# A change to a kernel

A Trainium2 kernel in raw Bass. Each change is traced through the code before it is run; then its result is given, and at the end why.

## The inputs

The reference program's inputs, by name, type and shape:

~~~text
x: float32 [8, 512, 256]
ctx_1024: float32 [8, 64, 256]
mask_BxS2_bf1: bool [8, 64]
mask_Bx1x1xS2_ff1: float32 [8, 1, 1, 64]
mask_SxS2_ik1: int32 [512, 64]
g_xattn: float32 [4]
g_ffn: float32 [4]
L0_xattn_Wq: float32 [256, 256]
L0_xattn_bq: float32 [256]
L0_xattn_Wkv: float32 [256, 512]
L0_xattn_bkv: float32 [512]
L0_xattn_Wo: float32 [256, 256]
L0_xattn_bo: float32 [256]
L0_ffn_gamma_light: float32 [256]
L0_ffn_wq_light: float32 [256, 512]
L0_ffn_wkv_light: float32 [256, 1024]
L0_ffn_wo_light: float32 [512, 256]
L0_ffn_q_routing_token: float32 [256]
L0_ffn_kv_routing_token: float32 [256]
L0_ffn_gamma_heavy: float32 [256]
L0_ffn_wq_heavy: float32 [256, 512]
L0_ffn_wkv_heavy: float32 [1024, 256]
L0_ffn_wo_heavy: float32 [512, 256]
L1_xattn_Wq: float32 [256, 256]
L1_xattn_bq: float32 [256]
L1_xattn_Wk: float32 [256, 256]
L1_xattn_bk: float32 [256]
L1_xattn_Wv: float32 [256, 256]
L1_xattn_bv: float32 [256]
L1_xattn_Wo: float32 [256, 256]
L1_xattn_bo: float32 [256]
L1_ffn_ln_gamma: float32 [256]
L1_ffn_ln_beta: float32 [256]
L1_ffn_fc1_q: int32 [256, 1024]
L1_ffn_fc1_scales: float32 [2, 1024]
L1_ffn_fc1_bias: float32 [1024]
L1_ffn_fc2_q: int32 [1024, 256]
L1_ffn_fc2_scales: float32 [8, 256]
L1_ffn_fc2_bias: float32 [256]
L2_xattn_Wq: float32 [256, 256]
L2_xattn_bq: float32 [256]
L2_xattn_Wk: float32 [256, 256]
L2_xattn_bk: float32 [256]
L2_xattn_Wv: float32 [256, 256]
L2_xattn_bv: float32 [256]
L2_ffn_wf: float32 [256, 256]
L2_ffn_uf: float32 [256, 256]
L2_ffn_bf: float32 [256]
L2_ffn_wi: float32 [256, 256]
L2_ffn_ui: float32 [256, 256]
L2_ffn_bi: float32 [256]
L2_ffn_wc: float32 [256, 256]
L2_ffn_uc: float32 [256, 256]
L2_ffn_bc: float32 [256]
L2_ffn_wo: float32 [256, 256]
L2_ffn_uo: float32 [256, 256]
L2_ffn_bo: float32 [256]
L2_ffn_in_c: float32 [256]
L3_xattn_w_q: float32 [256, 256]
L3_xattn_b_q: float32 [256]
L3_xattn_w_k: float32 [256, 256]
L3_xattn_b_k: float32 [256]
L3_xattn_w_v: float32 [256, 256]
L3_xattn_b_v: float32 [256]
L3_xattn_w_o: float32 [256, 256]
L3_xattn_b_o: float32 [256]
L3_ffn_gate_w: float32 [8, 256]
L3_ffn_rms_w: float32 [256]
L3_ffn_W1: float32 [8, 704, 256]
L3_ffn_W2: float32 [8, 704, 256]
L3_ffn_W3: float32 [8, 256, 704]
~~~

## The kernel

This version passes the check below. Parts that the changes do not touch are left out, as marked.

~~~python
from contextlib import ExitStack
from math import exp
import concourse.bass as bass
from concourse import mybir
import numpy as np
F32 = mybir.dt.float32
BF16 = mybir.dt.bfloat16
I32 = mybir.dt.int32
U8 = mybir.dt.uint8
ALU = mybir.AluOpType
ACT = mybir.ActivationFunctionType
AX_X = mybir.AxisListType.X
P = 128
B, S, D = 8, 512, 256
TB = S // P
NT = B * TB
KD = D // P
# ... lines 18 to 25 left out
STAGES = ["L0_xattn", "L0_ffn", "L1_xattn", "L1_ffn", "L2_xattn", "L2_ffn", "L3_xattn", "L3_ffn"]
# ... lines 27 to 37 left out
def shape_constants():
# ... lines 39 to 42 left out
    half = np.arange(2)
    for name, scale in (("of_head8", 64 ** -0.5), ("of_head4", 0.25)):
        out[name] = ((row[:, None] // HD) == half[None, :]).astype(f) * f(scale)
# ... lines 46 to 65 left out
    out["expert"] = np.broadcast_to(np.arange(8, dtype=f)[None, :], (P, 8)).copy()
    out["before"] = (q[:, None] < q[None, :]).astype(f)
    out["ones"] = np.ones((P, P), f)
    out["batch_slot"] = np.broadcast_to((q[:NT] // TB * 256).astype(f)[None, :], (P, NT)).copy()
    out["token"] = (np.arange(TB)[None, :] * P + p[:, None]).astype(f)
    out["region"] = np.broadcast_to((np.arange(NE) * (B * S + P)).astype(f)[None, :], (P, NE)).copy()
    out["slot_start"] = np.broadcast_to(P * np.arange(MOE_TILES, dtype=f)[None, :], (P, MOE_TILES)).copy()
    return out
ROTARY = ("cos_q", "sin_q", "cos_k", "sin_k")
OF_A_STAGE = ROTARY + ("earlier", "of_head8", "of_head4", "minus_max", "sums", "sums_of_tile")
# ... lines 76 to 113 left out
    def mark(self, ins):
        ins.then_inc(self.sem, 1)
        self.k += 1
# ... lines 117 to 126 left out
def flamingo_kernel(nc, T, out, stages):
    ctx = ExitStack()
    with ctx:
# ... lines 130 to 165 left out
        PS = ctx.enter_context(nc.psum_tensor("PS", [P, 8, 512], F32))
# ... lines 167 to 177 left out
        x_updated = sem("x_updated")
# ... lines 179 to 186 left out
        for k, name in enumerate(stages):
# ... lines 188 to 192 left out
            half = STAGES.index(name) % 2
            s.w = Carver(mem, half * W_N, (half + 1) * W_N)
            s.a = Carver(mem, 2 * W_N, 2 * W_N + A_N)
            s.mem = mem
            s.x_before = NT * k
# ... lines 198 to 215 left out
        def dve_layernorm(dve, order, s, i, last_read=None):
# ... lines 217 to 247 left out
        def stage_start(eng, s):
            if s.entered:
                return
            if not s.handed:
                eng.wait_ge(x_updated, s.x_before)
# ... lines 253 to 275 left out
        env.LN_MARKS, env.PS, env.act_copy_xnT, env.const = LN_MARKS, PS, act_copy_xnT, const
# ... lines 277 to 280 left out
        env.x_updated, env.xn, env.xnT, env.zeros_ready = x_updated, xn, xnT, zeros_ready
# ... lines 282 to 291 left out
        def _(sp):
            for k, s in enumerate(plans):
                if k > 0:
                    sp.wait_ge(x_updated, NT * k)
# ... lines 296 to 335 left out
        def _(act):
# ... lines 337 to 340 left out
            act.dma_start(tg[:, 0:4], T["g_xattn"].rearrange("(a n) -> a n", a=1).broadcast_to([P, 4])).then_inc(gates_loaded, 16)
            act.dma_start(tg[:, 4:8], T["g_ffn"].rearrange("(a n) -> a n", a=1).broadcast_to([P, 4])).then_inc(gates_loaded, 16)
# ... lines 343 to 377 left out
def plan_xattn(s, T, sem, small):
# ... lines 379 to 390 left out
    if s.rope:
        s.rotary = {n: take(w) for n, w in zip(ROTARY, (S, S, SC, SC))}
        s.first_loads += [(s.rotary[n], T["table_" + n]) for n in ("cos_k", "sin_k")]
    if s.masked:
        s.mask, s.mask_of_key = take(B * SC), take(B)
        mask = T["mask_L0" if s.rope else "mask_L1"].rearrange("a (b s) -> a b s", s=SC)
        s.mask_u8 = s.mask[:, 0:B * SC // 4].bitcast(U8)
        s.mask_of_key_u8 = s.mask_of_key[:, 0:B // 4].bitcast(U8)
        s.first_loads.append((s.mask_u8 if s.rope else s.mask, mask.rearrange("a b s -> a (b s)").broadcast_to([P, B * SC])))
        s.first_loads.append((s.mask_of_key_u8 if s.rope else s.mask_of_key, T["mask_of_key_L0" if s.rope else "mask_of_key_L1"]))
    s.loads += [weight(s.wq, "wq"), (s.bq, n["bq"])]
    if s.rope:
        s.loads += [(s.rotary[n], T["table_" + n]) for n in ("cos_q", "sin_q")]
    s.loads += [weight(s.wv, "wv"), (s.bv, T[f"{s.name}_bv"].broadcast_to([P, D])),
                (minus_max, T["table_minus_max"]),
                (s.sums, T["table_sums"]),
                (s.sums_of_tile.rearrange("p t n -> p (t n)"), T["table_sums_of_tile"]), weight(s.wo, "wo"), (s.bo, T[f"{s.name}_bo"].broadcast_to([P, D]))]
    s.kT = take(KD, B * SC)
    s.vbd = take(B, D)
    s.max = take(G, 2 * KD * TB)
    s.max_rest = take(G, 2 * KD * TB)
    s.max_parts = take(S // 2).bitcast(BF16)
    s.maxT = take(S).bitcast(BF16).rearrange("p (b n) -> p b n", b=2)
    take = s.a.take
    s.kbd = take(B, KD, P)
    s.qT = take(3, KD, S)
    s.gbo = take(D)
    s.mean_var, s.var_eps, s.rstd = take(NT, 2), take(NT), take(NT)
    s.probsT = take(KD, 4, S)
    s.o = take(2, KD, S)
    s.recip, s.recip_few = take(S), s.w.take(P)
    s.recip_end = s.a.at
    if L == "L1":
        s.a.at = s.previous.back_end
    if s.masked:
        s.keep = take(B * SC)
        s.bias_of_key = take(B)
        s.mask_row = take(B * SC // 2).bitcast(BF16)
        s.ones_row = take(P // 2).bitcast(BF16)
    if s.rope:
        s.raw, s.rot2 = take(KD, S), take(KD, S)
    s.handed = s.previous if L != "L0" else None
    s.stats_in_turn = {0: (2,), 1: (3, 4), 2: (5, 6, 7)} if L == "L3" else {0: (2, 3, 4), 1: (5, 6), 2: (7,)}
# ... lines 434 to 440 stand in the diff
    s.turns = B + 4 if s.front else B + 2
    s.units = plan_units(s, T, sem, small) if L == "L0" else None
    s.recips = T["recips"]
    s.sync_program = units_sync if s.units else recips_sync
    s.pe, s.act, s.dve, s.pool = xattn_pe, xattn_act, xattn_dve, xattn_pool
def turn_of(s, n):
    return n < B, 0 <= n - 1 < B, 0 <= n - 2 < B, s.front and 0 <= n - 3 < B, s.front and 0 <= n - 4 < B
def wait_for(eng, sem, value):
    if not (isinstance(value, int) and value <= 0):
        eng.wait_ge(sem, value)
def all_turns(eng, turn, order=None, marks=0):
    turn(0, 0, first=True)
    with eng.Fori(0, (B - 2) // 2) as j:
        if order is not None:
            order.turn(j, 2 * marks)
        turn(2 * j + 1, 1)
        turn(2 * j + 2, 0)
    if order is not None:
        order.end((B - 2) // 2)
    turn(B - 1, 1, ahead=False)
    turn(B, 0, ahead=False, drain=True)
BANK_O, BANK_DEN, BANK_M = 4, 5, 6
def routing_bank(b):
    return 0 if b >= B - 2 else BANK_M
def logits_bank(b):
    return 2 if b >= B - 2 else BANK_M
def max_part(s, part):
    n = 2 * KD * TB
    return s.max_parts.rearrange("p (g n) -> p g n", g=G)[:, :, part * n:(part + 1) * n]
def split_max(eng, order, s, b):
    eng.wait_ge(s.sems["max_ready"], 2 * (b + 1))
    order.mark(eng.tensor_copy(max_part(s, 0), s.max))
    order.settle()
    order.mark(eng.tensor_tensor(s.max_rest, s.max, max_part(s, 0), ALU.subtract))
    order.settle()
    order.mark(eng.tensor_copy(max_part(s, 1), s.max_rest))
    order.settle()
    eng.tensor_tensor(max_part(s, 2), s.max_rest, max_part(s, 1), ALU.subtract).then_inc(s.sems["max_split"], 1)
def spread_recips(sp, s, b, f):
# ... lines 480 to 485 left out
    sp.dma_start(s.recip, few.broadcast_to([NH // KD, HD, S])).then_inc(s.sems["recip_spread"], 16)
def fetch_partners(sp, s, b):
    sp.wait_ge(s.sems["q_ready"], KD * (b + 1))
    for even in range(2):
        sp.dma_start(s.rot2[even:P:2], s.raw[1 - even:P:2]).then_inc(s.sems["partners"], 16)
# ... lines 491 to 502 left out
def xattn_pe(pe, e, s):
    PS, nc = e.PS, e.nc
    pe.wait_ge(s.keys_loaded, 16 * len(s.first_loads))
    for f in range(KD):
# ... lines 507 to 509 left out
        last.then_inc(s.sems["k_psum"], 1)
# ... lines 511 to 513 left out
    if s.rope:
        pe.wait_ge(s.sems["k_ready"], KD)
        for f in range(KD):
            nc.tensor.matmul(PS[:, f, :], e.const("swap"), s.kT[:, f, :], start=True, stop=True)\
                .then_inc(s.sems["swap_psum"], 1)
    def token_values(p):
        wait_for(pe, s.sems["v_ready"], 2 * (p - 1))
# ... lines 521 to 524 left out
        last.then_inc(s.sems["v_psum"], 1)
# ... lines 526 to 531 left out
    def query(b, f):
# ... lines 533 to 536 left out
        last.then_inc(s.sems["q_psum"], 1)
    def first_partners(f):
        pe.wait_ge(s.sems["q_ready"], f + 1)
        nc.tensor.matmul(PS[:, BANK_M + f, :], e.const("swap"), s.raw[:, f, :], start=True, stop=True)\
            .then_inc(s.sems["swap_psum"], 1)
    def scores(b, f):
        if f == 0:
            pe.wait_ge(s.sems["q_roped"] if s.rope else s.sems["q_ready"], b + 1 if s.rope else KD * (b + 1))
# ... lines 545 to 547 left out
        qT = s.qT[:, b % 3, f, :]
        if s.masked:
            for g in range(G):
                row = s.mask_row[g * GR:g * GR + 1, :].rearrange("a (o b s) -> a o b s", o=1, s=SC)[:, :, s.of_turn[b]:s.of_turn[b] + 1, :]
                nc.tensor.matmul(PS[:, g, :], s.ones_row[g * GR:g * GR + 1, :],
                                 row.rearrange("a o b s -> a (o b) s").broadcast_to([1, HH, SC]), start=True, stop=False)
        for t in range(TB):
            for g in range(G):
                r = slice(g * GR, (g + 1) * GR)
                out = PS[:, g, :].rearrange("p (h t k) -> p h t k", h=2, t=TB)[:, :, t, :]
                last = nc.tensor.matmul(out, qT[r, t * P:(t + 1) * P], s.kbd[r, s.of_turn[b], f, :].rearrange("p (h k) -> p h k", h=2),
                                        start=not s.masked, stop=not s.masked or t == TB - 1)
        last.then_inc(s.sems["scores"], 1)
    def turn_max(b):
        pe.wait_ge(s.sems["max_split"], b + 1)
        if b == 0:
            pe.wait_ge(s.sems["v_ready"], B)
# ... lines 565 to 571 left out
    def scores_of_keys(b, f, after):
        pe.wait_ge(s.sems["maxT_ready"], b + 1)
        pe.wait_ge(s.sems["max_ready"], after)
        for g in range(G):
            r = slice(g * GR, (g + 1) * GR)
            nc.tensor.matmul(PS[:, g, :], s.kbd[r, s.of_turn[b], f, :], s.qT[r, b % 3, f, :], start=True, stop=False)
# ... lines 578 to 581 left out
    def values(b, f):
        if b == 0 and f == 0:
            pe.wait_ge(s.sems["v_ready"], B)
# ... lines 585 to 641 left out
        nc.tensor.matmul(out, e.const("before"), m.picked[:, TB * NE:(2 * TB + 1) * NE], start=True, stop=False)
# ... lines 643 to 651 left out
    pe.wait_ge(s.sems["keys"], 1)
    for n in range(B + 1 if s.front else s.turns):
        now, before, old, route, place = turn_of(s, n)
# ... lines 655 to 670 left out
        if n + 1 < B:
            if s.rope and n == 0:
                pe.wait_ge(s.sems["swap_read"], KD)
            else:
                pe.wait_ge(s.sems["q_ready"], KD * (n + 1))
            wait_for(pe, e.x_updated, s.x_before + TB * (n - 2) if n > 2 else 0)
# ... lines 677 to 691 left out
        def banks_free():
            if n + 1 < B:
                pe.wait_ge(s.sems["q_ready"], KD * (n + 2))
            else:
                wait_for(pe, e.x_updated, s.x_before + TB * min(n - 2, B) if n > 2 else 0)
# ... lines 697 to 719 left out
    if s.front:
        values(B - 1, 1)
        denominators(B - 1, 1)
        pe.wait_ge(e.x_updated, s.x_before + TB * (B - 1))
# ... lines 724 to 736 left out
def plan_units(s, T, sem, small):
    u = Names()
    u.token = s.w.take(D)
    s.loads.append((u.token, T["L0_ffn_q_routing_token"].broadcast_to([P, D])))
# ... lines 741 to 743 left out
    u.rnorm, u.scale, u.norm, u.shift, u.raw, u.dots = (c.take(NT) for _ in range(6))
# ... lines 745 to 747 left out
    u.sems = {n: sem(f"{s.name}_unit_{n}") for n in ("summed", "mean", "squared", "scaled", "ready", "product", "dot", "dots")}
# ... lines 749 to 764 left out
def sum_of_products(act, e, u, b):
    for t in range(TB):
        act.wait_ge(u.sems["product"], b + 1)
        tile = u.unit[:, b % 2, t, :]
        e.nc.scalar.activation(tile, tile, ACT.Copy, accum_out=u.raw[:, b * TB + t:b * TB + t + 1]).then_inc(u.sems["dot"], 1)
def product(pool, e, u, b):
    pool.wait_ge(u.stored[b % 2], 16 * (b // 2 + 1))
    tiles = u.unit[:, b % 2, :, :]
    e.nc.gpsimd.tensor_tensor(tiles, tiles, u.token.rearrange("p (o d) -> p o d", o=1).broadcast_to([P, TB, D]), ALU.mult)\
        .then_inc(u.sems["product"], 1)
def dots(pool, e, u, b):
    c = slice(b * TB, (b + 1) * TB)
    pool.wait_ge(u.sems["dot"], TB * (b + 1))
    e.nc.gpsimd.tensor_tensor(u.dots[:, c], u.raw[:, c], u.norm[:, c], ALU.mult).then_inc(u.sems["dots"], 1)
def xattn_act(act, order, e, s):
    PS, nc = e.PS, e.nc
# ... lines 781 to 784 left out
    for f in range(KD):
        act.wait_ge(s.sems["k_psum"], f + 1)
        nc.scalar.activation(s.kT[:, f, :], PS[:, s.k_bank + f, :], ACT.Identity, bias=s.bk[:, f:f + 1]).then_inc(s.sems["k_ready"], 1)
    def copy_xnT(b, k):
        act.wait_ge(s.xnT_psum, KD * b + k + 1)
        wait_for(act, s.sems["q_psum"], KD * b)
        nc.scalar.activation(e.xnT[:, k, :], PS[:, BANK_M + k, :], ACT.Copy).then_inc(s.xnT_ready, 1)
    def query(b, f):
        act.wait_ge(s.sems["q_psum"], KD * b + f + 1)
        if s.rope:
            wait_for(act, s.sems["q_roped"], b)
        nc.scalar.activation(s.raw[:, f, :] if s.rope else s.qT[:, b % 3, f, :], PS[:, BANK_M + f, :], ACT.Identity,
                             bias=s.bq[:, f:f + 1]).then_inc(s.sems["q_ready"], 1)
# ... lines 798 to 853 left out
    def unit_sums(b):
        act.wait_ge(e.x_updated, s.x_before + TB * (b + 1))
# ... lines 856 to 883 left out
    act.wait_ge(s.sems["keys"], 1)
    for n in range(B + 1 if s.front else s.turns):
        now, before, old, route, place = turn_of(s, n)
# ... lines 887 to 893 left out
        if handed and n == 1:
            act.wait_ge(e.x_updated, s.x_before)
# ... lines 896 to 900 left out
        if s.act_loads and 2 <= n < 6:
            act.wait_ge(e.x_updated, s.x_before)
# ... lines 903 to 942 left out
def xattn_dve(dve, order, e, s):
    PS = e.PS
    handed = s.handed if s.front else None
    def stats(b):
        if s.k == 0:
            dve.wait_ge(e.x_loaded[min(b, 2)], 16 * (B - 2) if b >= 2 else 16)
        if handed:
            dve.wait_ge(e.x_updated, s.x_before - NT + TB * (b + 1))
# ... lines 951 to 977 left out
    if s.masked:
        big = 3e38 if s.rope else 998244352.0
        order.mark(dve.tensor_scalar(s.mask_row, s.keep, 1.0, big, ALU.subtract, ALU.mult))
        order.mark(dve.tensor_scalar(s.bias_of_key, s.bias_of_key, 1.0, big, ALU.subtract, ALU.mult))
    if not s.front:
        apply(0)
    dve.wait_ge(s.sems["k_ready"], KD)
    if s.rope:
        cos = s.rotary["cos_k"].rearrange("p (o s) -> p o s", o=1).broadcast_to([P, B, SC])
        sin = s.rotary["sin_k"].rearrange("p (o s) -> p o s", o=1).broadcast_to([P, B, SC])
        for f in range(KD):
            dve.wait_ge(s.sems["swap_psum"], f + 1)
            order.mark(dve.tensor_tensor(s.probsT[:, 0, f, :].rearrange("p (b s) -> p b s", s=SC),
                                         PS[:, f, :].rearrange("p (b s) -> p b s", s=SC), sin, ALU.mult))
            kf = s.kT[:, f, :].rearrange("p (b s) -> p b s", s=SC)
            order.mark(dve.tensor_tensor(kf, kf, cos, ALU.mult))
        order.settle()
        order.mark(dve.tensor_tensor(s.kT, s.kT, s.probsT[:, 0, 0:KD, :], ALU.add))
    elif s.masked:
        for f in range(KD):
            order.mark(dve.tensor_tensor(s.kT[:, f, :], s.kT[:, f, :], s.keep, ALU.mult))
    order.settle()
    for f in range(KD):
        for h in range(2):
            order.mark(dve.tensor_scalar(s.kbd[:, :, f, h * SC:(h + 1) * SC], s.kT[:, f, :].rearrange("p (b s) -> p b s", s=SC),
                                         s.of_head[:, h:h + 1], None, ALU.mult))
    order.settle()
    dve.sem_inc(s.sems["keys"], 1)
    def place_values(p):
        dve.wait_ge(s.sems["v_psum"], p + 1)
        dve.wait_ge(s.sems["zeroed"], 2)
        src = PS[:, BANK_O + p % 2, :].rearrange("p (b j e d) -> p b j e d", b=2, e=2, d=HD)
        dst = s.vbd[:, 2 * p:2 * p + 2, :].rearrange("p b (j e d) -> p b j e d", e=2, d=HD)
        bv = s.bv.rearrange("p (o j e d) -> p o j e d", o=1, e=2, d=HD)
        for h in range(2):
            r = slice(h * SC, (h + 1) * SC)
            dve.tensor_tensor(dst[r, :, :, h, :], src[r, :, :, h, :], bv[r, :, :, h, :].broadcast_to([SC, 2, HH, HD]), ALU.add)\
                .then_inc(s.sems["v_ready"], 1)
# ... lines 1016 to 1024 stand in the diff
            dve.wait_ge(s.sems["swap_read"], KD)
        else:
# ... lines 1027 to 1032 stand in the diff
        dve.wait_ge(s.sems["scores"], 2 * b + f + 1)
        wait_for(dve, s.sems["maxT_psum"], b)
        dve.tensor_reduce(s.max[:, :, 8 * f:8 * f + 8],
                          PS[:, 0:G, :].rearrange("p g (a k) -> p g a k", k=SC), AX_X, ALU.max).then_inc(s.sems["max_ready"], 1)
    def reciprocals(b, f):
        dve.wait_ge(s.sems["den_psum"], KD * b + f + 1)
        if b == B - 1:
            dve.wait_ge(s.sems["o_ready"], KD * b + f)
            dve.reciprocal(s.recip, PS[:, BANK_DEN, :]).then_inc(s.sems["recip_ready"], 1)
        else:
            wait_for(dve, s.sems["recip_stored"], 16 * (KD * b + f))
            dve.reciprocal(s.recip_few, PS[:, BANK_DEN, 0:P]).then_inc(s.sems["recip_ready"], 1)
    def normalise(b, f):
        dve.wait_ge(s.sems["o_copied"], KD * b + f + 1)
        if b == B - 1:
            dve.wait_ge(s.sems["recip_ready"], KD * b + f + 1)
        else:
            dve.wait_ge(s.sems["recip_spread"], 16 * (KD * b + f + 1))
        o = s.o[:, b % 2, f, :]
        dve.tensor_tensor(o, o, s.recip, ALU.mult).then_inc(s.sems["o_ready"], 1)
    def add_out(b):
        dve.wait_ge(s.sems["biased"], b + 1)
        for t in range(TB):
            dve.wait_ge(s.sems["y_psum"], 2 * b + t // 2 + 1)
            tile = e.x_all[:, s.of_turn[b] * TB + t, :]
            dve.scalar_tensor_tensor(tile, PS[:, BANK_M + 1 - t // 2, (t % 2) * D:(t % 2 + 1) * D], s.gate, tile, ALU.mult, ALU.add)\
                .then_inc(e.x_updated, 1)
    m = s.front
    if m:
        order.mark(dve.memset(m.picked, 0.0))
        order.mark(dve.memset(m.pairs, 0.0))
        order.mark(dve.tensor_scalar(m.minus_gate, s.gate_out, -1.0, None, ALU.mult))
        order.mark(dve.memset(m.summed, 0.0))
        order.mark(dve.tensor_copy(m.next, e.const("region")))
        order.mark(dve.tensor_scalar(m.region_end, e.const("region"), float(RE), None, ALU.add))
    def place_rows(b):
        ranks = m.ranks[:, b % 2, :]
        dve.wait_ge(m.sems["ranks_ready"], b + 1)
        order.mark(dve.tensor_tensor(m.pos.rearrange("p (t n) -> p t n", n=NE), ranks[:, 0:TB * NE].rearrange("p (t n) -> p t n", n=NE),
                                     m.next.rearrange("p (o n) -> p o n", o=1).broadcast_to([P, TB, NE]), ALU.add))
        order.settle()
        order.mark(dve.tensor_tensor(m.placed, m.pick, m.pos.rearrange("p (o n) -> p o n", o=1).broadcast_to([P, 2, TB * NE]), ALU.mult))
# ... lines 1075 to 1091 left out
    def pick_experts(b):
# ... lines 1093 to 1104 left out
        order.mark(dve.tensor_tensor(
            m.pick.rearrange("p c (t n) -> p (c t) n", n=NE),
            e.const("expert").rearrange("p (o n) -> p o n", o=1).broadcast_to([P, 2 * TB, NE]),
            m.index_f[:, b % 2, :, :].rearrange("p c t -> p (c t)").rearrange("p (a o) -> p a o", o=1).broadcast_to([P, 2 * TB, NE]),
# ... lines 1109 to 1117 left out
    def norm_stats(b):
        dve.wait_ge(e.x_updated, s.x_before + TB * (b + 1))
# ... lines 1120 to 1148 left out
    dve.tensor_scalar(s.gbo, s.bo, s.gate, None, ALU.mult).then_inc(s.sems["setup"], 1)
    dve.wait_ge(s.sems["zeroed"], 2)
# ... lines 1151 to 1154 left out
    for n in range(B + 1 if s.front else s.turns):
        now, before, old, route, place = turn_of(s, n)
# ... lines 1157 to 1185 left out
        if now:
            if n == 0:
                dve.wait_ge(s.sems["zeroed"], 1)
# ... lines 1189 to 1199 left out
        if s.handed and not handed and n == 1:
            add_back(dve, e, s.handed, B - 1)
            dve.wait_ge(s.handed.sems["merged"], TB * B)
            dve.sem_inc(e.x_updated, NT)
# ... lines 1204 to 1233 left out
def xattn_pool(pool, order, e, s):
# ... lines 1235 to 1248 left out
    nc.gpsimd.memset(s.max_parts, 0.0).then_inc(s.sems["zeroed"], 1)
    nc.gpsimd.memset(s.vbd, 0.0).then_inc(s.sems["zeroed"], 1)
    if handed:
        xn_scales(0)
        for b in range(2, 5):
            tail_sum_on_pool(pool, e, handed, b)
    xn_scales(1)
    if handed:
        for b in range(5, B):
            tail_sum_on_pool(pool, e, handed, b)
    if s.handed and not handed:
        gather_back(pool, e, s.handed, B - 1)
    pool.wait_ge(s.sems["setup"], 1)
    def add_bias(b):
        pool.wait_ge(s.ln_ready, TB * (b + 1))
        tiles = e.x_all[:, s.of_turn[b] * TB:(s.of_turn[b] + 1) * TB, :]
        nc.gpsimd.tensor_tensor(tiles, tiles, s.gbo.rearrange("p (o d) -> p o d", o=1).broadcast_to([P, TB, D]),
                                ALU.add).then_inc(s.sems["biased"], 1)
    def step(ins):
        order.mark(ins)
        order.settle()
    def norm_powers(b):
        pool.wait_ge(m.sems["norm_var"], b + 1)
        wait_for(pool, m.sems["residual"], TB * (b - 1))
        nc.gpsimd.tensor_tensor(m.rstd[:, b % 2, :, :].rearrange("p c t -> p (c t)"), m.var.rearrange("p c t -> p (c t)"),
                                m.minus_half, ALU.pow).then_inc(m.sems["norm_rstd"], 1)
    def row_ends(b):
        y, par = m.y_rows[b % Y_BUFS], b % 2
        pool.wait_ge(m.sems["share_ready"], b + 1)
        pool.wait_ge(m.sems["y_ready"], TB * (b + 1))
        step(nc.gpsimd.tensor_scalar(m.weight, m.share[:, par, :], s.gate_out, None, ALU.mult))
        order.mark(nc.gpsimd.tensor_scalar(y[:, :, D].bitcast(I32), e.const("token"), float(b * S), None, ALU.add))
        order.mark(nc.gpsimd.tensor_copy(y[:, :, D + 1], m.index_f[:, par, 0, :]))
        step(nc.gpsimd.tensor_tensor(y[:, :, D + 2], m.ratio[:, par, :], m.weight, ALU.mult))
        step(nc.gpsimd.tensor_tensor(y[:, :, D + 3], m.weight, y[:, :, D + 2], ALU.subtract))
        pool.sem_inc(m.sems["meta_ready"], 1)
    def scatter(b, first, end):
        if b == 0 and first == 0:
            pool.wait_ge(m.filled, 16 * (NE + 1))
        pool.wait_ge(m.sems["slots"], b + 1)
        pool.wait_ge(m.sems["meta_ready"], b + 1)
        for i in range(first, end):
# ... lines 1291 to 1296 stand in the diff
        pool.wait_ge(u.sems["summed"], TB * (b + 1))
        nc.gpsimd.tensor_scalar(u.minus_mean[:, c], u.sum[:, c], -1.0 / D, None, ALU.mult).then_inc(u.sems["mean"], 1)
    def unit_scales(b):
        c = slice(b * TB, (b + 1) * TB)
        pool.wait_ge(u.sems["squared"], TB * (b + 1))
        step(nc.gpsimd.tensor_scalar(u.n2[:, c], u.ssq[:, c], 1.0 / D, LN_EPS, ALU.mult, ALU.add))
        step(nc.gpsimd.tensor_tensor(u.rstd[:, c], u.n2[:, c], e.minus_half[:], ALU.pow))
        step(nc.gpsimd.tensor_tensor(u.n2[:, c], u.rstd[:, c], u.rstd[:, c], ALU.mult))
        step(nc.gpsimd.tensor_tensor(u.n2[:, c], u.n2[:, c], u.ssq[:, c], ALU.mult))
        step(nc.gpsimd.tensor_scalar(u.n2[:, c], u.n2[:, c], 1e-24, None, ALU.max))
        step(nc.gpsimd.tensor_tensor(u.rnorm[:, c], u.n2[:, c], e.minus_half[:], ALU.pow))
        step(nc.gpsimd.tensor_tensor(u.scale[:, c], u.rstd[:, c], u.rnorm[:, c], ALU.mult))
        step(nc.gpsimd.tensor_tensor(u.norm[:, c], u.n2[:, c], u.rnorm[:, c], ALU.mult))
        nc.gpsimd.tensor_tensor(u.shift[:, c], u.minus_mean[:, c], u.scale[:, c], ALU.mult).then_inc(u.sems["scaled"], 1)
    def fold_gamma(w):
        c = s.next
        pool.wait_ge(c.weights_loaded, 16 * len(c.loads))
        for k in range(KD):
            g = c.gamma[w][:, k:k + 1]
            for matrix, times in ((c.wk, D ** 0.5), (c.wv, D ** 0.5), (c.wq, D ** 0.5 * CD ** -0.5)):
                nc.gpsimd.tensor_scalar(matrix[w][:, k, :], matrix[w][:, k, :], g, times, ALU.mult, ALU.mult)\
                    .then_inc(c.sems["setup"], 1)
    if u:
        add_bias(0)
        for n in range(B + 2):
            for b in s.stats_in_turn.get(n, ()):
# ... lines 1323 to 1328 stand in the diff
                fold_gamma(n)
            if n == B + 1:
                unit_scales(n - 3)
            if 0 <= n - 4:
                product(pool, e, u, n - 4)
            if n == B:
                dots(pool, e, u, n - 4)
            if 0 <= n - 3 < EARLY_UNITS and n != B + 1:
                unit_scales(n - 3)
            if 0 <= n - 4 < EARLY_UNITS - 2 and n != B:
                dots(pool, e, u, n - 4)
        return
    if not m:
        add_bias(0)
        for n in range(B):
            for b in s.stats_in_turn.get(n, ()):
                xn_scales(b)
            if n + 1 < B:
                add_bias(n + 1)
        return
    order.mark(nc.gpsimd.memset(m.minus_half, -0.5))
    order.settle()
    add_bias(0)
    for n in range(B + 1 if s.front else s.turns):
        now, before, old, route, place = turn_of(s, n)
        if place:
            row_ends(n - 4)
        for b in s.stats_in_turn.get(n, ()):
            xn_scales(b)
        if n + 1 < B:
            add_bias(n + 1)
        if route:
            norm_powers(n - 3)
        if place:
            if now:
                pool.wait_ge(s.sems["scores"], 2 * n + 2)
            scatter(n - 4, 0, 3)
            if before:
                pool.wait_ge(s.sems["shifted_psum"], 2 * n)
# ... lines 1368 to 1378 left out
def plan_ffn1(s, T, sem, small):
# ... lines 1380 to 1385 left out
    s.loads += [(s.q1, n["q1"].rearrange("p (k n) -> p k n", k=KD)),
                (s.sc1.rearrange("p k n -> p (k n)"), n["sc1"].broadcast_to([P, KD * FF])),
                (s.q2, n["q2"].rearrange("p (k n) -> p k n", k=KF)),
                (s.sc2.rearrange("p k n -> p (k n)"), n["sc2"].broadcast_to([P, KF * D])),
                (s.b1, n["b1"]), (s.gamma, n["gamma"]), (s.beta, n["beta"]), (s.b2, n["b2"].broadcast_to([P, D]))]
# ... lines 1391 to 1395 left out
    s.hn, s.gb2, s.half_gate = take(TB, D), take(D), take(1)
    s.sems = {n: sem(f"{s.name}_{n}") for n in (
        "setup", "var2_ready", "rstd2_ready", "hn_ready", "up_psum", "y_ready", "down_psum", "residual", "added")}
    s.handed = s.previous
    s.pe, s.act, s.dve, s.pool = ffn1_pe, ffn1_act, ffn1_dve, ffn1_pool
def ffn1_front_pe(pe, e, s, i):
    e.pe_transpose_xn(pe, s, i, src=s.hn, ready=s.sems["hn_ready"])
def ffn1_up(pe, e, s, i, n):
    if n == 0:
        pe.wait_ge(s.xnT_ready, KD * (i + 1))
    if n >= 2:
        pe.wait_ge(s.sems["y_ready"], KF * i + n - 1)
    for k in range(KD):
        last = e.nc.tensor.matmul(e.PS[:, 2 + n % 2, :], s.w1[:, k, n * P:(n + 1) * P], s.hT[:, k, :],
                                  start=k == 0, stop=k == KD - 1)
    last.then_inc(s.sems["up_psum"], 1)
def ffn1_pe(pe, e, s):
    PS, nc = e.PS, e.nc
    x = s.next
    def up(i, n):
        if i > 0:
            ffn1_up(pe, e, s, i, n)
    def down(i, t):
        wait_for(pe, s.sems["added"], TB * i + t - 1)
        for n in range(KF):
            if t == 0 and n >= KF - 2:
                pe.wait_ge(s.sems["y_ready"], KF * i + n + 1)
            last = nc.tensor.matmul(PS[:, 6 + t % 2, 0:D], s.yT[:, n, t * P:(t + 1) * P], s.w2[:, n, :],
                                    start=n == 0, stop=n == KF - 1)
        last.then_inc(s.sems["down_psum"], 1)
    for i in range(B):
        for n in range(4):
            up(i, n)
        if i > 0:
            xattn2_turn_rows(pe, e, x, i - 1)
        for n in range(4, 6):
            up(i, n)
        if i > 0:
            xattn2_scores(pe, e, x, i - 1)
# ... lines 1435 to 1456 stand in the diff
        if i + 1 < B:
            ffn1_front_pe(pe, e, s, i + 1)
        else:
            e.pe_transpose_xn(pe, x.next, 0)
        down(i, 3)
def ffn1_act(act, order, e, s):
    PS, nc = e.PS, e.nc
    x = s.next
    act.wait_ge(s.weights_loaded, 16 * len(s.loads))
    def front(i):
        for k in range(KD):
            act.wait_ge(s.xnT_psum, KD * i + k + 1)
            nc.scalar.activation(s.hT[:, k, :], PS[:, k, :], ACT.Identity, bias=s.beta[:, k:k + 1],
                                 scale=s.gamma[:, k:k + 1]).then_inc(s.xnT_ready, 1)
    def silu(i, n):
        act.wait_ge(s.sems["up_psum"], KF * i + n + 1)
        if n == 0:
            wait_for(act, s.sems["down_psum"], TB * i)
        nc.scalar.activation(s.yT[:, n, :], PS[:, 2 + n % 2, :], ACT.Silu, bias=s.b1[:, n:n + 1]).then_inc(s.sems["y_ready"], 1)
    front(0)
    for i in range(B):
        for n in range(4):
            silu(i, n)
        if i > 0:
            xattn2_copy_rows(act, e, x, i - 1)
        for n in range(4, KF):
            silu(i, n)
        if i == 0:
            xattn2_copy_keys(act, e, x)
        else:
            xattn2_exponentials(act, e, x, i - 1)
            xattn2_copy_probs(act, e, x, i - 1)
        if i + 1 < B:
            front(i + 1)
        else:
            e.act_copy_xnT(act, x.next, 0)
def ffn1_weights(dve, order, e, s, w):
    if w == 0:
# ... lines 1495 to 1497 left out
    else:
        order.mark(dve.scalar_tensor_tensor(s.w2, s.q2, 128.0, s.sc2, ALU.subtract, ALU.mult))
        order.settle()
        dve.tensor_scalar(s.gb2, s.b2, s.half_gate, None, ALU.mult).then_inc(s.sems["setup"], 1)
def ffn1_first_norm(dve, order, e, s, i):
    dve.wait_ge(e.x_updated, s.x_before - (NT - TB if i == 0 else 0))
# ... lines 1504 to 1522 left out
        order.mark(dve.bn_aggr(e.mean_var[:, t, :], e.stats[:, t, :]))
    order.settle()
    dve.tensor_scalar(e.var_eps[:], e.mean_var[:, :, 1], LN_EPS, None, ALU.add).then_inc(s.sems["var2_ready"], 1)
def ffn1_rows(dve, order, e, s, i):
    dve.wait_ge(s.sems["rstd2_ready"], i + 1)
    for t in range(TB):
        dve.tensor_scalar(s.hn[:, t, :], e.xn[:, t, :], e.mean_var[:, t, 0:1], e.rstd[:, t:t + 1],
                          ALU.subtract, ALU.mult).then_inc(s.sems["hn_ready"], 1)
def ffn1_dve(dve, order, e, s):
    PS = e.PS
    x = s.next
    def add_down(i, t):
        dve.wait_ge(s.sems["down_psum"], TB * i + t + 1)
        if t == 0:
            dve.wait_ge(s.sems["residual"], 2 * (i + 1))
        tile = e.x_all[:, OF_SLOT[i] * TB + t, :]
        dve.scalar_tensor_tensor(tile, PS[:, 6 + t % 2, 0:D], s.half_gate, tile, ALU.mult, ALU.add)\
            .then_inc(s.sems["added"], 1)
    for i in range(B):
        if i > 0:
            xattn2_norm(dve, order, e, x, i - 1)
        if i + 1 < B:
            ffn1_first_norm(dve, order, e, s, i + 1)
        else:
            ffn2_variance(dve, order, e, x.next, 0)
        if i > 0:
            xattn2_rows(dve, e, x, i - 1)
        if i + 1 < B:
            ffn1_second_norm(dve, order, e, s, i + 1)
            ffn1_rows(dve, order, e, s, i + 1)
        else:
            dve.wait_ge(s.sems["residual"], 2 * B)
            e.ln_apply(dve, x.next, 0)
        if i > 0:
            xattn2_shift(dve, order, e, x, i - 1)
            xattn2_sums(dve, order, e, x, i - 1)
        else:
            xattn2_masks(dve, order, e, x)
        add_down(i, 0)
# ... lines 1562 to 1572 stand in the diff
    x = s.next
    pool.wait_ge(s.sems["setup"], 1)
    def front(i):
        e.pool_rstd(pool, s, i)
        pool.wait_ge(s.sems["var2_ready"], i + 1)
        nc.gpsimd.tensor_tensor(e.rstd[:], e.var_eps[:], e.minus_half[:], ALU.pow).then_inc(s.sems["rstd2_ready"], 1)
    front(0)
    gate = s.gate.rearrange("p (o d) -> p o d", o=1).broadcast_to([P, TB, D])
    bias = s.gb2.rearrange("p (o d) -> p o d", o=1).broadcast_to([P, TB, D])
    for i in range(B):
        tiles = e.x_all[:, OF_SLOT[i] * TB:(OF_SLOT[i] + 1) * TB, :]
        pool.wait_ge(s.sems["hn_ready"], TB * (i + 1))
        nc.gpsimd.tensor_tensor(s.xng, e.xn[:], gate, ALU.mult).then_inc(s.sems["residual"], 1)
        pool.wait_ge(s.sems["residual"], 2 * i + 1)
        order.mark(nc.gpsimd.tensor_tensor(s.xng, s.xng, bias, ALU.add))
        order.settle()
        nc.gpsimd.tensor_tensor(tiles, tiles, s.xng, ALU.add).then_inc(s.sems["residual"], 1)
        if i > 0:
            xattn2_power(pool, e, x, i - 1)
        if i + 1 < B:
            front(i + 1)
        else:
            e.pool_rstd(pool, x.next, 0)
def plan_xattn2(s, T, sem, small):
    take = s.w.take
    s.wq, s.wk, s.wv = take(KD, D), take(KD, D), take(KD, D)
    s.bq, s.bk, s.bv = take(KD), take(KD), take(D)
    s.mask = take(TB, SC)
    n = {c: T[f"{s.name}_{c}"] for c in ("wq", "wk", "wv", "bq", "bk", "bv")}
    for c, w in (("wq", s.wq), ("wk", s.wk), ("wv", s.wv)):
        s.loads.append((w, n[c].rearrange("p (k n) -> p k n", k=KD)))
    s.loads += [(s.bq, n["bq"]), (s.bk, n["bk"]), (s.bv, n["bv"].broadcast_to([P, D])),
                (s.mask.bitcast(I32), T["mask_L2"].rearrange("(t p) s -> p t s", p=P))]
    s.a.at = s.a.at + KF * S
    take = s.a.take
    s.keep, s.bias = take(TB, SC), take(TB, SC)
    s.rows = take(TB, D)
    s.mean_var, s.var_eps, s.rstd = take(TB, 2), take(TB), take(TB)
    s.kT = s.rowsT = take(KD, B * SC)
# ... lines 1612 to 1619 left out
    s.sems = {n: sem(f"{s.name}_{n}") for n in (
        "k_psum", "k_ready", "qk_psum", "qk_ready", "v_psum", "v_ready", "scores", "shifted_ready",
# ... lines 1622 to 1624 left out
def xattn2_keys(pe, e, s):
    pe.wait_ge(e.sems_cleared, s.k - 1)
    pe.sem_inc(e.spare, 1)
    pe.wait_ge(s.weights_loaded, 16 * len(s.loads))
    for f in range(KD):
        for k in range(KD):
            last = e.nc.tensor.matmul(e.PS[:, 4 + f, :], s.wk[:, k, f * P:(f + 1) * P], e.ctx2T[:, k, :, 0:SC],
                                      start=k == 0, stop=k == KD - 1)
        last.then_inc(s.sems["k_psum"], 1)
def xattn2_queries_of_keys(pe, e, s, f):
    if f == 0:
        pe.wait_ge(s.sems["k_ready"], KD + 1)
    if f == 2:
        pe.wait_ge(s.sems["qk_ready"], 1)
    for k in range(KD):
        lhsT = s.wq[:, k, f * P:(f + 1) * P] if f < KD else s.bq_wide[:, k, :]
        last = e.nc.tensor.matmul(e.PS[:, 4 + f % 2, :], lhsT, s.kT[:, k, :], start=k == 0, stop=k == KD - 1)
    last.then_inc(s.sems["qk_psum"], 1)
def x2_value_bank(b):
    return (0, 0, 1, 1, 5, 5, 4, 4)[b]
def xattn2_values_of_keys(pe, e, s, half):
    for b in range(half * B // 2, (half + 1) * B // 2):
        if b >= B // 2:
            pe.wait_ge(s.sems["qk_ready"], 2 if x2_value_bank(b) == 5 else 3)
        for k in range(KD):
            last = e.nc.tensor.matmul(e.PS[0:SC, x2_value_bank(b), b % 2 * D:(b % 2 + 1) * D], e.ctx2T[:, k, b, 0:SC], s.wv[:, k, :],
                                      start=k == 0, stop=k == KD - 1)
        if b % 2 == 1:
            last.then_inc(s.sems["v_psum"], 1)
def xattn2_turn_rows(pe, e, s, j):
    e.pe_transpose_xn(pe, s, j, src=s.rows)
def xattn2_scores(pe, e, s, j):
# ... lines 1657 to 1659 left out
    if j == 0:
        pe.wait_ge(s.sems["v_ready"], B)
# ... lines 1662 to 1673 left out
def xattn2_out(pe, e, s, j, bank=0):
# ... lines 1675 to 1680 left out
def xattn2_copy_keys(act, e, s):
# ... lines 1682 to 1684 left out
    for f in range(KD):
        act.wait_ge(s.sems["k_psum"], f + 1)
        e.nc.scalar.activation(s.kT[:, f, :], e.PS[:, 4 + f, :], ACT.Identity, bias=s.bk[:, f:f + 1]).then_inc(s.sems["k_ready"], 1)
# ... lines 1688 to 1702 left out
def xattn2_masks(dve, order, e, s):
# ... lines 1704 to 1706 left out
    dve.tensor_copy(s.bq_wide, s.bq.rearrange("p (k o) -> p k o", o=1).broadcast_to([P, KD, P])).then_inc(s.sems["k_ready"], 1)
# ... lines 1708 to 1710 left out
def xattn2_add_bias(dve, e, s, half):
    for b in range(half * B // 2, (half + 1) * B // 2):
        dve.wait_ge(s.sems["v_psum"], b // 2 + 1)
        dve.tensor_tensor(s.v[0:SC, b, :], e.PS[0:SC, x2_value_bank(b), b % 2 * D:(b % 2 + 1) * D], s.bv[0:SC, :], ALU.add)\
            .then_inc(s.sems["v_ready"], 1)
# ... lines 1716 to 1736 left out
def xattn2_shift(dve, order, e, s, j):
    b = OF_SLOT[j]
    dve.wait_ge(s.sems["scores"], j + 1)
    qk_bias = s.qk_bias[:, b * SC:(b + 1) * SC].rearrange("p (o s) -> p o s", o=1).broadcast_to([P, TB, SC])
# ... lines 1741 to 1748 left out
    dve.tensor_tensor(s.sc, s.sc, s.maxes.rearrange("p (t o) -> p t o", o=1).broadcast_to([P, TB, SC]), ALU.subtract)\
# ... lines 1750 to 1758 left out
def xattn2_add(dve, e, s, j, bank=0):
    for t in range(TB):
        dve.wait_ge(s.sems["out_psum"], 2 * j + t // 2 + 1)
        tile = e.x_all[:, OF_SLOT[j] * TB + t, :]
        dve.scalar_tensor_tensor(tile, e.PS[:, bank + t // 2, t % 2 * D:(t % 2 + 1) * D], s.scale[:, t:t + 1], tile,
                                 ALU.mult, ALU.add).then_inc(e.x_updated, 2)
def xattn2_last_pe(pe, e, s):
# ... lines 1766 to 1780 left out
    xattn2_out(pe, e, s, j, bank=4)
    ffn2_own(pe, e, f, 3)
    pe.wait_ge(e.x_updated, f.x_before)
# ... lines 1784 to 1799 left out
def xattn2_last_dve(dve, order, e, s):
# ... lines 1801 to 1803 left out
    dve.tensor_copy(f.cT, f.c0.rearrange("p (k o) -> p k o", o=1).broadcast_to([P, KD, S])).then_inc(f.sems["c_ready"], 1)
# ... lines 1805 to 1811 left out
    xattn2_add(dve, e, s, j, bank=4)
# ... lines 1813 to 1819 left out
def plan_ffn2(s, T, sem, small):
# ... lines 1821 to 1832 left out
    s.loads += [(s.wo, T["L2_ffn_wo"].rearrange("p (k n) -> p k n", k=KD)),
                (s.uo, T["L2_ffn_uo"].rearrange("p (k n) -> p k n", k=KD)),
                (s.bo, T["L2_ffn_bo"].broadcast_to([P, D])), (s.c0, T["L2_ffn_in_c"])]
# ... lines 1836 to 1843 left out
    s.sems = {n: s.own_sem(f"{s.name}_{n}") for n in (
        "gate_psum", "gate_ready", "c_ready", "own_psum", "own_ready", "last_psum", "last_ready", "sum_ready", "pool_sum", "tanh_ready")}
# ... lines 1846 to 1867 left out
    PS, nc = e.PS, e.nc
# ... lines 1869 to 1926 left out
def tail_add(dve, e, f, b):
    dve.wait_ge(f.sems["tanh_ready"], b + 1)
    tiles = e.x_all[:, b * TB:(b + 1) * TB, :]
    dve.scalar_tensor_tensor(tiles, f.own[:, b * TB:(b + 1) * TB, :], f.gate, tiles, ALU.mult, ALU.add).then_inc(e.x_updated, TB)
# ... lines 1931 to 1988 left out
    m.sems = {n: sem(f"{s.name}_{n}") for n in (
        "norm_var", "norm_rstd", "norm_ready", "y_ready", "residual", "yT_psum", "yT_ready", "lr_psum", "lr_ready",
        "xn_shift", "diff_ready", "ratio_ready", "share_ready", "picked", "ranks_psum", "ranks_ready", "slots", "meta_ready")}
# ... lines 1992 to 2025 left out
    s.sems = {n: sem(f"{s.name}_{n}") for n in (
        "tiles_ready", "weights_ready", "rowT_psum", "rowT_ready", "up_psum", "gate_psum", "silu_ready", "meta_part", "meta_ready",
        "h_ready", "y_psum", "y_copied")}
# ... lines 2029 to 2072 left out
    PS, nc = e.PS, e.nc
# ... lines 2074 to 2120 left out
    PS, nc = e.PS, e.nc
# ... lines 2122 to 2171 left out
def moe_dve(dve, order, e, s):
    PS = e.PS
# ... lines 2174 to 2178 left out
    def wide(ap, axis, shape):
        return ap.rearrange("p (o a) -> p o a" if axis == 0 else "p (a o) -> p a o", o=1).broadcast_to(shape)
# ... lines 2181 to 2266 left out
def plan_colt(s, T, sem, small):
# ... lines 2268 to 2282 left out
    s.kT, s.qT, s.v = take(2, S), take(2, S), take(3, TB, P)
# ... lines 2284 to 2291 left out
    s.earlier = s.a.take(TB, S)
# ... lines 2293 to 2307 left out
    s.sems = {n: sem(f"{s.name}_{n}") for n in (
        "setup", "sumsq_ready", "rnorm_ready", "unit_ready", "dots_ready", "cd_psum",
# ... lines 2310 to 2315 left out
    for part in ("light", "heavy"):
        heavy = part == "heavy"
        names = ("loaded", "xT_psum", "xT_ready", "k_psum", "k_ready", "v_psum", "v_ready", "q_psum", "q_ready", "scores",
# ... lines 2319 to 2321 left out
        p.heavy, p.sems = heavy, {n: sem(f"{s.name}_{part}_{n}") for n in names}
# ... lines 2323 to 2345 left out
def colt_sync(sp, e, s):
# ... lines 2347 to 2370 left out
    sp.dma_start(s.row_scores, s.T["row_scores"].rearrange("(o n) -> o n", o=1).broadcast_to([P, B * S]))\
# ... lines 2372 to 2396 left out
    for i in range(B):
        if i >= 1 and i + 1 < B:
            sp.wait_ge(heavy.sems["v_psum"], CT * i)
# ... lines 2400 to 2430 left out
def colt_pe(pe, e, s):
    PS, nc = e.PS, e.nc
    pe.wait_ge(s.sems["setup"], 2 * 3 * KD)
# ... lines 2434 to 2436 left out
    def turn_x(i):
        pe.wait_ge(light.sems["loaded"], 16 * (i + 1))
        for k in range(KD):
            if i > 0:
                pe.wait_ge(light.sems["q_ready"] if k else light.sems["v_ready"], CT * i)
# ... lines 2442 to 2447 left out
    def keys(p, j):
        i, m = j // CT, j % CT
        if m == 0:
            if p.heavy and i == 0:
                pe.wait_ge(light.sems["v_ready"], LIGHT_STEPS)
            elif p.heavy:
                pe.wait_ge(p.sems["v_ready"], j)
# ... lines 2455 to 2459 left out
        else:
            pe.wait_ge(p.sems["v_ready"], j)
# ... lines 2462 to 2464 left out
        last.then_inc(p.sems["k_psum"], 1)
    def values_of_tokens(p, j):
        m = j % CT
        if p.heavy and j == 0:
            pe.wait_ge(light.sems["q_ready"], LIGHT_STEPS)
        elif m > 0 or p.heavy:
            pe.wait_ge(p.sems["q_ready"], j)
# ... lines 2472 to 2475 left out
        last.then_inc(p.sems["v_psum"], 1)
    def turn_routed(i):
        pe.wait_ge(heavy.sems["k_ready"], CT * i + 1)
# ... lines 2479 to 2484 left out
    def queries(p, j):
        i, m = j // CT, j % CT
        if p.heavy and m == 0:
            pe.wait_ge(p.sems["v_ready"], j + 1)
            pe.wait_ge(p.sems["qx_ready"], i + 1)
        else:
            pe.wait_ge(p.sems["k_ready"], j + 1)
# ... lines 2492 to 2495 left out
        last.then_inc(p.sems["q_psum"], 1)
    def light_scores(j):
        g = place(light, j)
        light_sems = light.sems
        pe.wait_ge(light_sems["k_ready"], j + 1)
        pe.wait_ge(light_sems["q_ready"], j + 1)
        wait_for(pe, light_sems["exp_ready"], 2 * j)
        for t in range(TB):
            for h in range(2):
                r, c = slice(h * CD, (h + 1) * CD), slice(t * P, (t + 1) * P)
                last = nc.tensor.matmul(PS[:, BANK_S + h, c], s.qT[r, g % 2, c], s.kT[r, g % 2, c], start=True, stop=True)
        last.then_inc(light_sems["scores"], 1)
    def heavy_scores(u):
        j, qt = u // QT, u % QT
        g = place(heavy, j)
        pe.wait_ge(heavy.sems["k_ready"], j + 1)
        pe.wait_ge(heavy.sems["q_ready"], j + 1)
# ... lines 2513 to 2515 left out
        for h in range(2):
            r = slice(h * CD, (h + 1) * CD)
            last = nc.tensor.matmul(PS[:, BANK_S + h, :], s.qT[r, g % 2, qt * P:(qt + 1) * P], s.kT[r, g % 2, :],
# ... lines 2519 to 2568 left out
    keys(light, 0)
    values_of_tokens(light, 0)
    queries(light, 0)
    for j in range(LIGHT_STEPS):
# ... lines 2573 to 2576 left out
        keys(p, nxt)
# ... lines 2578 to 2598 left out
    for u in range(HEAVY_STEPS + 3):
# ... lines 2600 to 2604 left out
        if u % QT == 0 and nxt < LIGHT_STEPS:
            keys(heavy, nxt)
# ... lines 2607 to 2623 left out
def colt_act(act, order, e, s):
    PS, nc = e.PS, e.nc
# ... lines 2626 to 2633 left out
    def copy_values(p, j):
        act.wait_ge(p.sems["v_psum"], j + 1)
        nc.scalar.activation(s.v[:, place(p, j) % 3, :, :], PS[:, BANK[p.heavy, "v", j], :].rearrange("p (t d) -> p t d", d=P),
                             ACT.Copy).then_inc(p.sems["v_ready"], 1)
    def copy_routed(i):
        act.wait_ge(heavy.sems["qx_psum"], i + 1)
        wait_for(act, heavy.sems["q_psum"], CT * i)
        nc.scalar.activation(s.hxT, PS[:, BANK[True, "r", i], :].rearrange("p (k n) -> p k n", k=KD), ACT.Copy)\
            .then_inc(heavy.sems["qx_ready"], 1)
    def copy_queries(p, j):
        wide = NQ if p.heavy else S
        act.wait_ge(p.sems["q_psum"], j + 1)
        nc.scalar.activation(s.qT[:, place(p, j) % 2, 0:wide], PS[:, BANK[p.heavy, "q", j], 0:wide], ACT.Copy)\
            .then_inc(p.sems["q_ready"], 1)
# ... lines 2648 to 2734 left out
def colt_dve(dve, order, e, s):
    PS = e.PS
# ... lines 2737 to 2743 left out
    def copy_keys(p, j):
        dve.wait_ge(p.sems["k_psum"], j + 1)
        dve.tensor_copy(s.kT[:, place(p, j) % 2, :], PS[:, BANK[p.heavy, "k", j], :]).then_inc(p.sems["k_ready"], 1)
# ... lines 2747 to 2769 left out
    for t in range(TB):
        n = b * TB + t
        order.mark(dve.tensor_tensor_reduce(s.junk4[:, t, :], u.unit[:, b % 2, t, :], u.token, 1.0, 0.0, ALU.mult, ALU.add,
                                            u.raw[:, n:n + 1]))
    order.settle()
    dve.tensor_tensor(u.dots[:, c], u.raw[:, c], u.norm[:, c], ALU.mult).then_inc(s.sems["dots_ready"], 1)
    def route_step(r):
        order.settle()
        order.mark(dve.scalar_tensor_tensor(s.e_min[0:B, :], s.e[0:B, :], s.limit[0:B, r % 2:r % 2 + 1], s.per_k[0:B, :].broadcast_to([B, S]),
# ... lines 2779 to 2917 left out
def colt_pool(pool, order, e, s):
# ... lines 2919 to 2937 left out
    for j in range(LIGHT_STEPS):
        pool.wait_ge(light.sems["recip_ready"], j + 1)
        for h in range(2):
            probs = s.probs[:, j % 2, h, :].rearrange("p (t k) -> p t k", k=P)
            recip = s.recip[:, j % 2, TB * h:TB * (h + 1)].rearrange("p (t o) -> p t o", o=1).broadcast_to([P, TB, P])
# ... lines 2943 to 3035 left out
~~~

## The check

Each version is built for the chip and then run in the instruction-level simulator with its race detector on. The run must end, and the outputs must be finite and agree with the reference within bounds. A version can fail by a data race, a semaphore race, a deadlock, NaN or inf, wrong values, a read of memory that it has not written, or a refusal by the build. The simulator fills memory that was never written with NaN and refuses most reads of bytes that still belong to an earlier tile. The race detector takes semaphore waits and drains, with what follows from them, as order. Queue order serves between TensorE's matmuls and transposes, except in the row-tile case below; on another engine it does not order a compute instruction's write after an earlier compute instruction's read, whatever the distance. It also counts as data races, when nothing orders them, two engines on one PSUM bank and 32-partition quadrant, reads included; two matmuls from different row tiles of one tiling mode into one bank and quadrant; and two Pool instructions in which different Q7 cores both read or both write the same 16 partitions, the cores being counted from each operand's start partition. A wait on an engine's compute instruction covers its earlier compute instructions. Most reads of SBUF or PSUM bytes last written under another tensor's name are refused, padding included.

## Change 1, to the kernel above

~~~diff
--- before.py
+++ after.py
@@ -434,7 +434,7 @@
     s.of_turn = tuple(reversed(range(B))) if L == "L1" else tuple(range(B))
     s.k_bank = 2 if L == "L1" else 0
     s.sems = {n: sem(f"{s.name}_{n}") for n in (
-        "k_psum", "k_ready", "v_psum", "v_ready", "keys", "zeroed", "setup", "q_psum", "q_ready", "swap_psum", "swap_read", "partners", "q_roped",
+        "k_psum", "k_ready", "v_psum", "v_ready", "keys", "zeroed", "setup", "q_psum", "q_ready", "swap_psum", "swap_read", "partners", "cos_ready", "q_roped",
         "scores", "max_ready", "max_split", "maxT_psum", "maxT_ready", "shifted_psum", "exp_ready", "pv_psum",
         "o_copied", "den_psum", "recip_ready", "recip_stored", "recip_spread", "o_ready", "y_psum", "biased")}
     s.front = plan_routing(s, T, sem, small) if L == "L3" else None
@@ -1016,9 +1016,9 @@
     def rotate(b):
         rot = s.qT[:, b % 3, :, :]
         dve.wait_ge(s.sems["q_ready"], KD * (b + 1))
-        order.mark(dve.tensor_tensor(rot, s.raw, s.rotary["cos_q"].rearrange("p (o s) -> p o s", o=1).broadcast_to([P, KD, S]),
-                                     ALU.mult))
         if b == 0:
+            order.mark(dve.tensor_tensor(rot, s.raw, s.rotary["cos_q"].rearrange("p (o s) -> p o s", o=1).broadcast_to([P, KD, S]),
+                                         ALU.mult))
             for f in range(KD):
                 dve.wait_ge(s.sems["swap_psum"], KD + f + 1)
                 dve.tensor_tensor(s.rot2[:, f, :], PS[:, BANK_M + f, :], s.rotary["sin_q"], ALU.mult).then_inc(s.sems["swap_read"], 1)
@@ -1027,6 +1027,7 @@
             dve.wait_ge(s.sems["partners"], 32 * b)
             order.mark(dve.tensor_tensor(s.rot2, s.rot2, s.rotary["sin_q"].rearrange("p (o s) -> p o s", o=1).broadcast_to([P, KD, S]),
                                          ALU.mult))
+            dve.wait_ge(s.sems["cos_ready"], b)
         order.settle()
         dve.tensor_tensor(rot, rot, s.rot2, ALU.add).then_inc(s.sems["q_roped"], 1)
     def maxima(b, f):
@@ -1291,6 +1292,10 @@
             t, c = i // 2, i % 2
             nc.gpsimd.indirect_dma_start(m.T["slots"], bass.IndirectOffsetOnAxis(m.slot_u[:, b % 2, c * TB + t:c * TB + t + 1], 0),
                                          m.y_rows[b % Y_BUFS][:, t, :], None).then_inc(m.scattered_s[b % Y_BUFS], 16)
+    def cos_part(b):
+        pool.wait_ge(s.sems["q_ready"], KD * (b + 1))
+        nc.gpsimd.tensor_tensor(s.qT[:, b % 3, :, :], s.raw, s.rotary["cos_q"].rearrange("p (o s) -> p o s", o=1).broadcast_to([P, KD, S]),
+                                ALU.mult).then_inc(s.sems["cos_ready"], 1)
     u = s.units
     def unit_mean(b):
         c = slice(b * TB, (b + 1) * TB)
@@ -1323,6 +1328,7 @@
                 xn_scales(b)
             if n + 1 < B:
                 add_bias(n + 1)
+                cos_part(n + 1)
             if 0 <= n - 3 < EARLY_UNITS:
                 unit_mean(n - 3)
             if n < 2:
@@ -1435,22 +1441,20 @@
         for n in range(6, KF):
             up(i, n)
         if i == 0:
-            xattn2_keys(pe, e, x)
+            pe.wait_ge(e.x_updated, s.x_before)
         down(i, 0)
-        if i == 0:
-            xattn2_queries_of_keys(pe, e, x, 0)
-            xattn2_queries_of_keys(pe, e, x, 1)
-        else:
+        if i > 0:
             xattn2_turn_probs(pe, e, x, i - 1)
         down(i, 1)
-        if i == 0:
-            xattn2_queries_of_keys(pe, e, x, 2)
-            xattn2_values_of_keys(pe, e, x, 0)
-        else:
+        if i > 0:
             xattn2_out(pe, e, x, i - 1)
         down(i, 2)
         if i == 0:
-            xattn2_values_of_keys(pe, e, x, 1)
+            xattn2_keys(pe, e, x)
+            for f in range(3):
+                xattn2_queries_of_keys(pe, e, x, f)
+            for half in range(2):
+                xattn2_values_of_keys(pe, e, x, half)
             pe.wait_ge(x.sems["v_ready"], B // 2)
         else:
             pe.wait_ge(e.x_updated, s.x_before + 2 * TB * i)
@@ -1562,11 +1566,10 @@
         add_down(i, 1)
         if i > 0:
             xattn2_add(dve, e, x, i - 1)
-        else:
-            xattn2_add_bias(dve, e, x, 0)
         add_down(i, 2)
         if i == 0:
-            xattn2_add_bias(dve, e, x, 1)
+            for half in range(2):
+                xattn2_add_bias(dve, e, x, half)
         add_down(i, 3)
 def ffn1_pool(pool, order, e, s):
     nc = e.nc
~~~

### Trace

1. The diff, in order.
   - Plan: adds the semaphore `cos_ready` to every `plan_xattn` stage.
   - `rotate`: DVE keeps the cosine product only for b == 0. For b > 0 it waits `cos_ready` >= b.
   - Pool: new `cos_part(b)` writes `qT[:, b % 3]` from `raw` and `cos_q`. It is called after `add_bias(n + 1)` in the `if u:` loop.
   - `ffn1_pe`, i == 0: a wait on `x_updated` before `down(0, 0)`. Keys, three query products and both value halves move behind `down(0, 2)`; banks 4, 5, 0, 1.
   - `ffn1_dve`, i == 0: `xattn2_add_bias` half 0 moves behind `add_down(i, 2)`, next to half 1.

2. Counts of `cos_ready`. The Pool loop is `for n in range(B + 2)` with `n + 1 < B`, so n = 0..6 calls `cos_part(1)` to `cos_part(7)`, seven increments. DVE waits 1 at b = 1, 4 at b = 4 and 7 at b = 7. Pool is the only incrementer, and the value b is reached by `cos_part(b)` itself. `units` exists only where `L == "L0"`, and the rope branch picks `mask_L0`, so the calls and the waits lie in the same stage. The counts match.

3. Is `raw` overwritten while Pool reads it? ACT's `query(b + 1)` has `wait_for(act, s.sems["q_roped"], b + 1)`. That increment is the add of `rotate(b)`, which DVE issues after `dve.wait_ge(s.sems["cos_ready"], b)`. So Pool's read of `raw` for b is complete first. The read after the write is held by `pool.wait_ge(s.sems["q_ready"], KD * (b + 1))`: 4 at b = 1, 16 at b = 7. Closed at both ends.

4. Does Pool write a `qT` slot that TensorE still reads? `cos_part(4)` writes slot 1, last used by b = 1. The readers are `scores(1, f)` in turn 1 and `scores_of_keys(1, f)`, whose stage `before` is n - 1, so turn 2. Query 4 belongs to turn 3 (the `n + 1 < B` block). Its last matmul increments `q_psum`, a wait on which covers earlier TensorE work; the Trainium skill's PSUM page says matmuls start and complete in program order. ACT waits `q_psum` and raises `q_ready`, on which Pool waits. The exact line of `scores_of_keys` in its turn is left out, but a whole turn lies between. `cos_part(7)`, slot 1 against b = 4, has the same distance.

5. Is the sum on DVE ordered? The `rot2` product is marked and then `order.settle()` follows. The `rot` input from Pool is held by `cos_ready`. At b = 0 the cosine product is still marked before the settle. DVE's b = 0 write of slot 0 precedes `cos_part(3)` through `q_roped`, the scores and step 4's chain.

6. Who wrote `cos_q` for Pool? It is in `s.loads`, and so is `bo`. Pool has waited `s.sems["setup"]`, raised by DVE's `gbo` from `bo`; the wait for the loads is in left-out lines. DVE's `rotate(0)`, which reads `cos_q`, also precedes: `query(1)` waits `q_roped` >= 1, so `cos_part(1)` comes after that read. Operands are SBUF and fp32 over 128 partitions from partition 0, hence legal for GpSimd, and the Q7 cores keep their own partitions.

7. Can Pool's new place block itself? Pool turn n needs `q_ready` 2(n + 2) before `unit_mean(n - 3)`. `query(n + 1)` on ACT needs `q_roped` n + 1, hence `cos_part(n)`, in Pool turn n - 1, ahead of that turn's unit work. At n = 3: `cos_part(4)` needs query 4, which needs `cos_part(3)` from turn 2. At n = 4, Pool has passed `unit_scales(0)` of turn 3, which needs ACT's sums and squares of tile group 0, with `x_updated` at 4 from `add_out(0)` in DVE turn 2. At n = 6, Pool must have passed `product(1)` and `dots(1)` of turn 5.
   The danger is ACT taking unit work of turn n ahead of `query(n + 1)`, or the store for `product` standing behind DVE work after `rotate`. Those lines of ACT, DVE and SP are left out. The printed lines show no cycle: the unit data lag three to four turns. It stays the largest unresolved risk.

8. `down(0, 0)` without keys ahead of it. It writes bank 6, and `down(0, 1)` bank 7. L1's `add_out` reads `BANK_M + 1 - t // 2`, banks 7 and 6, and increments `x_updated` after each tile. The new `pe.wait_ge(e.x_updated, s.x_before)` asks for all of them. DVE finishes L1's `add_out` before `ffn1_dve`, so the wait is met without ffn1's own `down`. The keys carried `sems_cleared` and `weights_loaded`; both still precede the first `k_psum`, and `down` uses only ffn1's semaphores and `w2`.

9. Moved TensorE work and banks. Keys write 4 and 5. `f == 0` waits `k_ready` KD + 1 = 3, so both banks have been read. f = 1 writes 5; f = 2 writes 4 after `qk_ready` 1. Values half 0 write 0, 0, 1, 1, and half 1 writes 5, 5, 4, 4 after `qk_ready` 2 and 3. Then `v_ready` >= 4 frees banks 0 and 1 for `ffn1_front_pe(1)`. While DVE reads 5 and 4, TensorE writes 0, 1 and then 7: no shared bank.

10. Does the order cycle? TensorE: `down(0, 2)` waits `added` 1, from DVE's `add_down(0, 0)` behind `xattn2_masks`. The printed line of the masks only raises `k_ready`; their left-out lines might wait, but nothing printed makes them wait for query products. ACT reaches `xattn2_copy_keys` after silu 7, which needs no `down` at i = 0, and then stands at `front(1)` after it. DVE does `add_down` 0, 1, 2, then add_bias with `v_psum` 1, 1, 2, 2, 3, 3, 4, 4. Four `v_ready` release TensorE, whose `down(0, 3)` waits `added` 2, already there. `add_down(0, 3)` follows. No cycle. Had half 0 stayed before `add_down(0, 2)`, the trip would still end; the move matches TensorE's order.

11. `kT` and `rowsT` share memory. The query products read `kT` in i = 0, and the row copies come after i = 1's transposes on TensorE, whose completion covers the earlier reads. Closed.

12. Semaphores: one more per `plan_xattn`, three plans, out of the 256 on the core, of which some are reserved; the total cannot be formed from printed lines.

13. Weighing: no data race found. The riskiest new access is Pool's write of `qT[:, b % 3]`, closed by `pool.wait_ge(s.sems["q_ready"], KD * (b + 1))`. The leftover doubt is a queue cycle in left-out ACT or SP lines at step 7, ahead of the semaphore budget. The forecast is a pass.

Verdict before the run: it passes the check (chance of passing: 73 in 100).

### Result

The version passed the check. It also gave the right result on a Trainium2 chip.

## Why change 1 passed

A near version failed with a data race:

~~~text
PsumBankConflict: PSUM bank conflict (core 0): DVE READ(PS) and the earlier PE WRITE(PS) both use PSUM bank 6, partitions 0-31, and nothing orders them: the earlier instruction is PE instruction #4933 and engine DVE is only synchronized with PE instructions through #4932.
Prior Instruction I-20456 :  PE Matmult out=[dt.float32@PS_set+3072:[[4096, 128], [1, 256]]] in=[dt.float32@mem_set+11264:[[35532, 128], [1, 256]], dt.float32@mem_set+18432:[[35532, 128], [1, 128]]] start_tensor_calc=True stop_tensor_calc=False tile_size=(128, 128) tile_position=(0, 0) 
[cut]
~~~

From that version to this one:

~~~diff
--- before.py
+++ after.py
@@ -1441,4 +1441,6 @@
         for n in range(6, KF):
             up(i, n)
+        if i == 0:
+            pe.wait_ge(e.x_updated, s.x_before)
         down(i, 0)
         if i > 0:
~~~

The pass holds most narrowly at `down(0, 0)`. It writes bank 6 (`6 + t % 2`). L1's last `add_out` reads banks 7, 7, 6, 6 through `BANK_M + 1 - t // 2`, and without a wait may still be doing so. The first matmul of `down(0, 0)` has no wait of its own: `added` is asked for -1, which `wait_for` skips, and `y_ready` is asked for only from `n >= KF - 2`.

The added `pe.wait_ge(e.x_updated, s.x_before)` makes TensorE wait for every `add_out` tile of L1, since each read increments `x_updated`. The near version differs by that wait and its `if i == 0:` alone. Its message names a PE write at `PS_set+3072`, which is 6 x 512, 256 columns wide, with start set and stop not set, as the first matmul of `down` is. DVE is ordered only through #4932, likely L1's last output matmul, and #4933 likely opens `down(0, 0)`; the DVE instruction is not named.

In the earlier kernel `xattn2_keys` stood ahead. Its `pe.wait_ge(e.sems_cleared, s.k - 1)` likely gave the order, through SP's `sp.wait_ge(x_updated, NT * k)`; the clearing lines are left out.

The rule that two engines on one bank and quadrant need an order stands in the check, the message and the PSUM skill page, which calls it a hardware error. The near version on a chip: not run.

The trace in hindsight. Step 8 decided it: it named bank 6, the reads of banks 7 and 6, and the wait that orders them. It did not say that the moved keys' `sems_cleared` wait had likely held that order before. Step 1 is false in one detail: value half 1 already stood behind `down(0, 2)`, and only half 0 moved there. Step 4's "a whole turn lies between" overstates: turn 3 follows turn 2 directly, and it is TensorE's program order that puts query 4 behind `scores_of_keys(1, f)`. 

Step 13 gave the Pool write of `qT` as the riskiest access; the near version broke at step 8's place.

Step 7 rested on left-out ACT, DVE and SP lines and on the unprinted `EARLY_UNITS`; step 10 on the unprinted `KF` ("silu 7") and the masks' left-out lines; step 6 on a left-out load wait; step 4 on a left-out call. The pass settles for the simulator the doubts over a cycle in steps 7 and 10 and over the semaphore total in step 12.

To carry over. When a block is moved later on TensorE, list the waits it carried, and check whether the matmuls now exposed ahead of it write a PSUM bank that the previous stage's VectorE reads have not finished with.
